# A change to a kernel

A Trainium2 kernel in raw Bass. Each change is traced through the code before it is run; then its result is given, and at the end why.

## The inputs

The reference program's inputs, by name, type and shape:

~~~text
L0_attn_a_x: float32 [4, 512, 128]
L0_attn_a_W: float32 [400, 128]
L0_attn_b_Wi: float32 [128, 128]
L0_attn_b_Wf: float32 [128, 128]
L0_attn_b_Wg: float32 [128, 128]
L0_attn_b_conv_i: float32 [128, 4]
L0_attn_b_conv_f: float32 [128, 4]
L0_attn_b_g_norm_weight: float32 [128]
L0_attn_b_Wo: float32 [128, 128]
L0_ffn_gate_w: float32 [8, 128]
L0_ffn_expert_bias: float32 [8]
L0_ffn_w1: float32 [8, 128, 352]
L0_ffn_w2: float32 [8, 352, 128]
L0_ffn_w3: float32 [8, 128, 352]
~~~

## The kernel

This version passes the check below. Parts that the changes do not touch are left out, as marked.

~~~python
from contextlib import ExitStack
import concourse.bass as bass
from concourse import mybir
F32 = mybir.dt.float32
BF16 = mybir.dt.bfloat16
I32 = mybir.dt.int32
U32 = mybir.dt.uint32
ALU = mybir.AluOpType
ACT = mybir.ActivationFunctionType
AX = mybir.AxisListType
ADD, SUB, MUL = ALU.add, ALU.subtract, ALU.mult
P = 128
B, T, C = 4, 512, 128
NT = B * T // P
TB = T // P
H, HS = 16, 8
VW = HS + 1
GH = 4
NG = H // GH
GROUPS = B * NG
NE, HID = 8, 352
# ... lines 22 to 24 left out
HT = NT // 2
JOBS = 23
ALL = 4 * JOBS
ROWS, OUTS = 12, 8
# ... lines 29 to 35 left out
UNITS = 10
PAIRS = UNITS // 2
def unit_plan():
    plan = []
    for r in range(0, GH, 2):
# ... lines 41 to 43 left out
def block_at(r, i, j):
    if i == j:
        return PLAN.index(("diag", r)), P * j
    if j == 1:
        return PLAN.index(("mid", r - r % 2)), 256 * (r % 2) + P * (i - 2)
    u = PLAN.index(("far", r))
    return (u, P * (i - 1)) if j == 0 else (u, 384)
def build(nc, x, W, Wi, Wf, Wg, conv_i, conv_f, gnw, Wo, gate_w, ebias, w1, w2, w3, out):
# ... lines 52 to 55 left out
    gates_d = nc.dram_tensor("gates", [B, 2, 3, H, T], BF16, kind="Internal").ap()
    yr_d = [nc.dram_tensor(f"token_out{m}", [(HT * TOPK + JOBS) * P, C], F32, kind="Internal").ap() for m in range(4)]
    with ExitStack() as ctx:
        def sb(name, shape, dt=F32):
            return ctx.enter_context(nc.sbuf_tensor(name, shape, dt))
        def sem(name):
            return ctx.enter_context(nc.semaphore(name))
# ... lines 63 to 72 left out
        io128 = sb("io128", [P, HT])
        carry1 = sb("carry1", [P, NE, HT])
        zeros = sb("zeros", [P, C])
        mhalf = sb("mhalf", [P, HT])
        iolane = sb("iolane", [P, P])
        idhi = sb("idhi", [P, 1])
        idlo = sb("idlo", [P, TOPK, HT])
        idpad = sb("idpad", [P, JOBS])
        ebt = sb("ebt", [P, NE])
        WT = sb("WT", [P, 3 * C + H])
        gwT = sb("gwT", [P, NE])
        xt = sb("xt", [P, NT, C])
        xh = sb("xh", [P, NT, C])
        xT = sb("xT", [P, NT * P])
        xs = xT[:, :].rearrange("p (i k c) -> p i k c", i=HT, k=TOPK)
        st6 = sb("st6", [P, NT, 6])
# ... lines 89 to 94 stand in the diff
        s_eb = sem("s_eb")
        s_dve = sem("s_dve")
        s_act = sem("s_act")
        s_pool = sem("s_pool")
# ... lines 99 to 104 stand in the diff
        count = {"dve": 0, "act": 0, "pool": 0}
        own = {"dve": (nc.vector, s_dve), "act": (nc.scalar, s_act), "pool": (nc.gpsimd, s_pool)}
        def link(ins, who="dve"):
            count[who] += 1
            engine, done = own[who]
            ins.then_inc(done, 1)
            engine.wait_ge(done, count[who])
        def bc(ap, shape):
            return ap.to_broadcast(shape)
        NORMS = [(1, 0), (1, 1), (1, 2), (1, 3), (2, 0), (2, 1), (3, 0), (3, 1), (2, 2), (2, 3), (3, 2), (3, 3)]
        def norm_number(n, b):
            return b if n == 0 else B + NORMS.index((n, b))
        def batch(b):
            return slice(TB * b, TB * b + TB)
        def norm_stats_half(hf):
            v = nc.vector
            t = slice(HT * hf, HT * hf + HT)
            for i in range(HT * hf, HT * hf + HT):
                ins = v.bn_stats(st6[:, i, :], xt[:, i, :])
            link(ins)
            for i in range(HT * hf, HT * hf + HT):
                ins = v.bn_aggr(mv[:, i, :], st6[:, i, :])
            link(ins)
            v.tensor_scalar(lnv[:, t], mv[:, t, 1], LN_EPS, None, ADD).then_inc(s_var, 1)
        def norm_root_half(hf):
            g = nc.gpsimd
            t = slice(HT * hf, HT * hf + HT)
            g.wait_ge(s_var, hf + 1)
            g.tensor_tensor(lnr[:, t], lnv[:, t], mhalf[:, :], ALU.pow).then_inc(s_std, 1)
        def norm_apply_half(hf):
            v = nc.vector
# ... lines 136 to 142 stand in the diff
            if n == 2:
                v.wait_ge(s_xm, b + 1)
            if n == 3:
                v.wait_ge(s_xr, TB * (b + 1))
# ... lines 147 to 169 stand in the diff
        def turn_scalar(n, b, bank):
            a = nc.scalar
            a.wait_ge(s_xTp, norm_number(n, b) + 1)
            stored = {1: hf_of(b), 2: 1 + hf_of(b), 3: 1 + hf_of(b)}.get(n, 0)
            if stored:
                a.wait_ge(s_xs, 32 * stored)
            a.activation(xT[:, 512 * b:512 * b + 512], ps[:, bank, :], ACT.Copy).then_inc(s_xT, 1)
        def hf_of(b):
            return b // 2
        L8 = sb("L8", [P, HT, NE])
        V8 = sb("V8", [P, HT, NE])
        Q8 = sb("Q8", [P, HT, NE])
        oh = sb("oh", [P, TOPK, HT, NE])
        m1 = sb("m1", [P, HT])
        m2 = sb("m2", [P, HT])
# ... lines 185 to 191 left out
        first = sb("first", [P, NE])
# ... lines 193 to 209 left out
        room = sb("room", [P, (2 * B + B) * T])
        qk = room[:, 0:2 * B * T].rearrange("p (n b t) -> p n b t", n=2, b=B)
        gk = room[0:3 * H, 2 * B * T:3 * B * T].bitcast(BF16).rearrange("r (b n t) -> r b n t", b=B, n=2)
        w13 = room[:, 0:NE * 2 * HID].rearrange("p (e m h) -> p e m h", e=NE, m=2)
        room2 = sb("room2", [P, 2 * 3 * T])
        part = room2[:, :].bitcast(BF16).rearrange("p (a n k t) -> p a n k t", a=2, n=2, k=3)
        rest = sb("rest", [P, 2, T])
        inlane = rest[:, :, :].rearrange("p n t -> p (n t)").bitcast(BF16).rearrange("p (r l) -> p r l", r=TOPK * HT)
        tiled = sb("tiled", [P, ROWS * C])
        rows = tiled[:, :].rearrange("p (n c) -> p n c", n=ROWS)
        def gate_keys(G, r):
            own, n = slice(96, 102), T // 2
            free = xh[own, (2 + G % 2) * TB:(3 + G % 2) * TB, :].rearrange("p i c -> p (i c)")
# ... lines 223 to 232 left out
        mx = asb("mx", [P, B, 2])
        mxa = asb("mxa", [P, B, 2])
        fs = asb("fs", [P, B])
        feps = asb("feps", [P, B])
        va = asb("va", [P, NT, H, VW])
        z = asb("z", [P, NT, H])
        az = asb("az", [P, NT, H])
        lg = asb("lg", [P, NT, H])
        Gt = asb("Gt", [P, B, TB, H])
        Ct = asb("Ct", [P, B, TB, H])
        dec = asb("dec", [P, B, NOFF, H])
        rowf = asb("rowf", [P, B, TB, H])
# ... lines 245 to 252 left out
        tmp = asb("tmp", [P, 3, GH, VW])
# ... lines 254 to 273 left out
        s_part = sem("s_part")
# ... lines 275 to 295 left out
        PARTS = 9
        STACKS = 16 * 7
        STORES = 16 * 9
        def proj_sync():
            sp = nc.sync
            for b in range(B):
                sp.dma_start(xt[:, TB * b:TB * b + TB, :], x_rows[:, TB * b:TB * b + TB, :]).then_inc(s_x, 16)
# ... lines 303 to 316 left out
        def keys_sync(G):
            sp, b = nc.sync, G // NG
            if G < 2:
                sp.wait_ge(s_vzp, 3 + G)
                for r in range(GH):
                    gates = gate_keys(G, r)[0:3].rearrange("p (n c) -> p n c", c=P)
                    sp.dma_start(gates, bc(onesb[0:3, :].unsqueeze(1), [3, gates.shape[1], P])).then_inc(s_keys[G], 16)
            else:
                sp.wait_ge(s_D, GH * (G - 1))
            for r in range(GH):
                sp.dma_start(gate_keys(G, r)[3:6], gates_d[b, 1, :, GH * (G % NG) + r, :]).then_inc(s_keys[G % 2], 16)
        def stack_sync(n):
            sp, b, half, slot = nc.sync, n // 2, n % 2, n % 2
            if half == 0:
                sp.wait_ge(s_part, PARTS * (b + 1))
# ... lines 332 to 334 left out
                for which, pieces in ((0, 3), (1, 5)):
                    for k in range(pieces):
                        sp.dma_start(parts_d[b % 2, which, :, k, :, :], part[:, b % 2, which, k % 3, :]).then_inc(s_store, 16)
# ... lines 338 to 340 left out
            if n >= 2:
                sp.wait_ge(s_S, PAIRS * 2 * (n - 1))
# ... lines 343 to 352 left out
        def const_pool():
            g = nc.gpsimd
            def part1(t, v):
                link(g.memset(t[:], v), who="pool")
# ... lines 357 to 367 left out
            link(g.memset(mhalf[:, :], -0.5), who="pool")
# ... lines 369 to 445 left out
        def proj_scalar(b):
            a = nc.scalar
            if b == 0:
                a.wait_ge(s_wT, 1)
                a.activation(WT[:, :], ps[:, 7, 0:3 * C + H], ACT.Copy).then_inc(s_wTc, 1)
                a.activation(gwT[:, :], ps[:, 7, 3 * C + H:3 * C + H + NE], ACT.Copy).then_inc(s_wTc, 1)
            turn_scalar(0, b, b % 2)
            for n in range(2):
                a.wait_ge(s_qkp, 2 * b + n + 1)
                a.activation(qk[:, n, b, :], ps[:, 2 + n, :], ACT.Copy).then_inc(s_qk, 1)
            a.wait_ge(s_vzp, b + 1)
            a.wait_ge(s_const, 6)
            for t in range(0, TB, 2):
                i = TB * b + t
                src = ps[:, 4 + t // 2, :].rearrange("p (n c) -> p n c", n=2)
                for k in range(2):
                    a.activation(va[:, i + k, :, 0:HS], src[:, k, 0:C].rearrange("p (h d) -> p h d", h=H), ACT.Copy)
                a.activation(z[:, i:i + 2, :], src[:, :, C:C + H], ACT.Copy).then_inc(s_vz, 1)
        def gates_scalar(hf):
# ... lines 465 to 467 left out
            link(a.activation(az[:, t], z[:, t], ACT.Abs), who="act")
            link(a.activation(az[:, t], az[:, t], ACT.Exp, scale=-1.0), who="act")
            a.activation(az[:, t], az[:, t], ACT.Ln, bias=1.0).then_inc(s_l, 1)
# ... lines 471 to 502 left out
        def gate_rows_vector(b):
# ... lines 504 to 507 left out
            v.tensor_scalar(gk[:, b, 1, :], gk[:, b, 0, :], -1.0, None, MUL).then_inc(s_gpart, 1)
        def bound_vector(hf):
            v = nc.vector
            for b in range(2 * hf, 2 * hf + 2):
                for n in range(2):
                    v.wait_ge(s_qk, 2 * b + n + 1)
                    v.tensor_reduce(mx[:, b, n:n + 1], qk[:, n, b, :], AX.X, ALU.max, apply_absolute_value=True).then_inc(s_mx, 1)
        def bound_scale_vector(hf):
# ... lines 516 to 518 left out
            link(v.tensor_scalar(mxa[:, b2, :], mxa[:, b2, :], 1e-8, None, MUL))
            link(v.tensor_tensor(fs[:, b2], mxa[:, b2, 0], mxa[:, b2, 1], MUL))
            link(v.tensor_scalar(fs[:, b2], fs[:, b2], 1e-20, 1e30, ALU.max, ALU.min))
            link(v.reciprocal(fs[:, b2], fs[:, b2]))
            link(v.tensor_scalar(fs[:, b2], fs[:, b2], 1.25, 1.0, MUL, ALU.min))
            v.tensor_scalar(feps[:, b2], fs[:, b2], LOG_EPS, None, MUL).then_inc(s_fs, 1)
        def parts_vector(b, step):
            v = nc.vector
            pt = part[:, b % 2]
            done = PARTS * b
            n = (step - 1) % 2
            if step == 0:
                if b >= 2:
                    v.wait_ge(s_store, STORES * (b - 1))
                v.tensor_scalar(qk[:, 0, b, :], qk[:, 0, b, :], fs[:, b:b + 1], None, MUL).then_inc(s_part, 1)
            elif step <= 2:
# ... lines 535 to 548 stand in the diff
                g.wait_ge(s_exp, 2 * (b // 2) + 2)
                g.wait_ge(s_vz, 2 * b + 2)
                if b >= 2:
                    g.wait_ge(s_pv, 2 * NG * (b - 1))
            j = OFF[n][1]
            g.tensor_tensor(vp[:, b % 2, n, :, :], va[:, TB * b + j, :, :],
                            bc(dec[:, b, n, :].unsqueeze(2), [P, H, VW]), MUL).then_inc(s_vp, 1)
        AT_OFF, AT_DIA = PAIRS + 3, PAIRS + 4
# ... lines 557 to 562 stand in the diff
                stage(G)
        def heads_of(p):
            return [PLAN[u][1] for u in (2 * p, 2 * p + 1) if PLAN[u][0] == "diag"]
        def scores_tensor(G, p):
            pe = nc.tensor
            b, g = divmod(G, NG)
            n, half = 2 * b + g // 2, g % 2
            slot = n % 2
            U = PAIRS * G + p
            if p == 0 and half == 0:
                pe.wait_ge(s_stack[slot], STACKS * (b + 1))
            if p == 0:
                pe.wait_ge(s_keys[G % 2], 16 * GH * (G // 2 + 2))
            if U >= 2:
                pe.wait_ge(s_A, U - 1)
            for u in (2 * p, 2 * p + 1):
# ... lines 579 to 594 left out
            for r in heads_of(p):
                hh = GH * G + r
                if hh:
                    pe.wait_ge(s_E, hh)
# ... lines 599 to 605 left out
        def off_sums_tensor(G):
            pe = nc.tensor
            b, g = divmod(G, NG)
            pe.wait_ge(s_vp, NOFF * (b + 1))
            pe.wait_ge(s_Q, PAIRS * (G + 1))
            if G:
                pe.wait_ge(s_Y, 2 * G - 1)
            for n, (i, j) in enumerate(OFF):
                for r in range(GH):
                    u, col = block_at(r, i, j)
                    ins = pe.matmul(ps[32 * r:32 * r + VW, BK_OFF, P * i:P * i + P], vp[:, b % 2, n, GH * g + r, :],
                                    PP[:, G % 2, u, col:col + P], start=(n == 0), stop=False, skip_group_check=True)
            ins.then_inc(s_pv, 1)
        def diagonal_sums_tensor(G):
            pe = nc.tensor
            b, g = divmod(G, NG)
            pe.wait_ge(s_PD, GH * (G + 1))
            if G:
                pe.wait_ge(s_Y, 2 * G)
            for j in range(TB):
                for r in range(GH):
                    u, col = block_at(r, j, j)
                    ins = pe.matmul(ps[32 * r:32 * r + VW, BK_DIA, P * j:P * j + P], va[:, TB * b + j, GH * g + r, :],
# ... lines 629 to 637 left out
        def heads_tensor():
            pe = nc.tensor
            pe.wait_ge(s_gT, B)
            pe.wait_ge(s_vz, 2 * B)
# ... lines 642 to 644 left out
            for U in range(LAST):
                if U < PAIRS * GROUPS:
                    scores_tensor(*divmod(U, PAIRS))
# ... lines 648 to 652 left out
                if U in TAIL:
                    job_tensor(TAIL.index(U))
        def heads_vector():
            v = nc.vector
            v.wait_ge(s_vz, 2 * B)
            for k in (BK_OFF, BK_DIA):
                v.memset(ps[:, k, :], 0.0).then_inc(s_zb, 1)
            for U in range(LAST):
                if U < PAIRS * GROUPS:
                    v.wait_ge(s_S, U + 1)
                    if U >= 3:
                        v.wait_ge(s_Q, U - 2)
                    bank = BK_S + 2 * (U % 2)
                    v.tensor_scalar(A[:, U % 3, :].bitcast(I32), ps[:, bank:bank + 2, :].rearrange("p k t -> p (k t)").bitcast(I32),
                                    0x7fffffff, None, ALU.bitwise_and).then_inc(s_A, 1)
# ... lines 668 to 675 stand in the diff
        def combine_vector(G, part2):
            v = nc.vector
            b, g = divmod(G, NG)
            v.wait_ge(s_OT, 2 * G + 1 + part2)
            turned = ps[:, BK_DIA if part2 else BK_OFF, :].rearrange("p (k r c) -> p k r c", r=GH, c=32)[:, :, :, 0:VW]
            hs = slice(GH * g, GH * g + GH)
            if not part2:
                v.tensor_tensor(tmp[:], turned[:, 0:3], bc(rowf[:, b, 1:TB, hs].unsqueeze(3), [P, 3, GH, VW]), MUL).then_inc(s_Y, 1)
                return
            v.wait_ge(s_Y, 2 * G + 1)
# ... lines 686 to 694 stand in the diff
        def square_scalar(G, p):
            a = nc.scalar
            U = PAIRS * G + p
            a.wait_ge(s_A, U + 1)
            if G >= 2 and p == 0:
                a.wait_ge(s_pv, 2 * (G - 1))
            a.activation(PP[:, G % 2, 2 * p:2 * p + 2, :].rearrange("p k t -> p (k t)"), A[:, U % 3, :], ACT.Square,
                         bias=feps[:, G // NG:G // NG + 1]).then_inc(s_Q, 1)
        def gate_scalar(G, r):
            a = nc.scalar
            hh = GH * G + r
            a.wait_ge(s_D, hh + 1)
            if hh >= 4:
                a.wait_ge(s_PD, hh - 3)
            a.activation(E[:, hh % 4, :], ps[:, BK_D, :], ACT.Exp).then_inc(s_E, 1)
        def take_sums_scalar(G, diagonal):
            a = nc.scalar
            a.wait_ge(s_pv, 2 * G + 1 + diagonal)
            if G:
                a.wait_ge(s_OT, 2 * G - 1 + diagonal)
            if diagonal:
                a.activation(OT[:, 3:7, :].rearrange("p k t -> p (k t)"), ps[:, BK_DIA, :], ACT.Copy).then_inc(s_Od, 1)
            else:
                a.activation(OT[:, 0:3, :].rearrange("p k t -> p (k t)"), ps[:, BK_OFF, P:512], ACT.Copy).then_inc(s_Oo, 1)
        def heads_scalar():
            a = nc.scalar
            a.wait_ge(s_fs, 2)
            for U in range(LAST):
                prepare_heads_scalar(U, True)
                if U < PAIRS * GROUPS:
                    G, p = divmod(U, PAIRS)
# ... lines 726 to 731 stand in the diff
                if U in TAIL:
                    job_scalar(TAIL.index(U))
        def heads_pool():
            g = nc.gpsimd
            for G in range(GROUPS):
                for r in range(GH):
                    u = PLAN.index(("diag", r))
                    hh = GH * G + r
                    g.wait_ge(s_E, hh + 1)
                    g.wait_ge(s_Q, PAIRS * G + u // 2 + 1)
                    w = PP[:, G % 2, u, :]
                    g.tensor_tensor(w, w, E[:, hh % 4, :], MUL).then_inc(s_PD, 1)
                    prepare_heads_pool(hh)
                    n = GH * (G % NG) + r - GH - 2
                    if 0 <= n < NOFF and G // NG + 1 < B:
                        decayed_pool(G // NG + 1, n)
# ... lines 748 to 766 left out
        msq = sb("msq", [P, B, TB])
        rms = sb("rms", [P, B, TB])
# ... lines 769 to 784 left out
        s_row = [sem(f"s_row{k}") for k in range(ROWS)]
# ... lines 786 to 797 left out
        s_cf = sem("s_cf")
        s_fg = sem("s_fg")
        s_ci = sem("s_ci")
        s_gnh = sem("s_gnh")
        s_raw = sem("s_raw")
        s_th = sem("s_th")
        s_si = sem("s_si")
        s_sg = sem("s_sg")
        s_u = sem("s_u")
        s_rec = sem("s_rec")
        s_og = sem("s_og")
        s_sq = sem("s_sq")
        s_ho = sem("s_ho")
        s_ms = sem("s_ms")
        s_rt = sem("s_rt")
# ... lines 813 to 822 stand in the diff
        def later(first, scale):
            at = {'add x': (0, 1), 'stats x': (1, 2), 'apply x': (2, 3), 'turn x': (3, 4), 'project': (4, 6), 'taps': (4, 6),
                  'conv f': (4, 7), 'tanh': (5, 8), 'conv i': (5, 8), 'gate': (5, 8), 'silu': (6, 9), 'recur': (6, 9),
                  'squares': (7, 10), 'finish': (8, 10), 'means': (8, 10), 'out': (10, 11),
                  'stats y': (10, 12), 'apply y': (11, 13), 'turn y': (12, 14),
                  'logits': 15, 'softmax': 15, 'exp': 15, 'top': 16, 'first': 16, 'second': 17, 'ranks': 18, 'weigh': 17,
                  'scale': scale, 'slots': 18, 'spread': 19, 'lanes': (19, 20), 'number': 20, 'ids': 20, 'experts': 20,
                  'root x': (-2, -1), 'rms': (6, 8), 'root y': (8, 10)}
            return {k: tuple(n + first for n in slots) if type(slots) is tuple else slots + first for k, slots in at.items()}
        IN_LATER = {1: later(3, (17, 18)), 2: later(1, (18, 19))}
        LAST_SLOT = {0: JOBS, 1: 24, 2: JOBS, 3: JOBS}
        ADDS_IN_LAST = (4, 5)
        X_USES = [("turn", 1, 0), ("turn", 1, 1), ("logits", 0), ("ranks", 0), ("number", 0), ("turn", 1, 2), ("turn", 1, 3),
                  ("logits", 1), ("ranks", 1), ("number", 1)]
        for m in (1, 2):
            X_USES += [("turn", 2, 2 * m - 2), ("turn", 2, 2 * m - 1), ("gate", 2 * m - 2), ("gate", 2 * m - 1), ("means", 2 * m - 2), ("means", 2 * m - 1),
                       ("turn", 3, 2 * m - 2), ("turn", 3, 2 * m - 1), ("logits", m + 1), ("ranks", m + 1), ("number", m + 1)]
        def bank_x_tensor(*which):
            n = X_USES.index(which)
# ... lines 842 to 844 left out
            if kind == "turn":
                nc.tensor.wait_ge(s_xT, norm_number(*X_USES[n - 1][1:]) + 1)
# ... lines 847 to 850 left out
            else:
                nc.tensor.wait_ge({"logits": s_rd, "ranks": s_rk, "number": s_id}[kind], k + 1)
# ... lines 853 to 855 left out
        def weights_sync():
            sp = nc.sync
            sp.wait_ge(s_part, PARTS * B)
            sp.wait_ge(s_store, STORES * B)
# ... lines 860 to 863 left out
        def prepare_tensor(m, stage):
            pe = nc.tensor
            n, hf = 1 + 2 * (m // 2), m % 2
            if stage == "logits":
                pe.wait_ge(s_xT, norm_number(n, 2 * hf + 1) + 1)
                bank_x_tensor("logits", m)
# ... lines 870 to 873 left out
            if stage == "ranks":
                pe.wait_ge(s_M, m + 1)
                bank_x_tensor("ranks", m)
# ... lines 877 to 879 left out
            if stage == "number":
                bank_x_tensor("number", m)
# ... lines 882 to 888 left out
        def prepare_scalar(m, stage):
            a = nc.scalar
            if stage == "exp":
                a.wait_ge(s_rd, m + 1)
                a.activation(L8[:], L8[:], ACT.Exp).then_inc(s_re, 1)
            if stage == "high":
                a.wait_ge(s_eq, m + 1)
                a.activation(injobid[:, :, 0, :], injob[:], ACT.Copy, scale=idhi[:, 0:1]).then_inc(s_in, 1)
        def scale_scalar(m, part2):
# ... lines 898 to 900 left out
            for i in range(TB * part2, TB * part2 + TB):
                for k in range(TOPK):
                    ins = a.activation(xs[:, i, k, :], xh[:, HT * hf + i, :], ACT.Copy, scale=wts[:, k, i:i + 1])
            ins.then_inc(s_scaled, 1)
        def prepare_vector(m, stage):
# ... lines 906 to 913 left out
            if stage == "softmax":
# ... lines 915 to 921 left out
            if stage == "top":
# ... lines 923 to 925 left out
                link(v.tensor_tensor(L8[:], L8[:], e8(m1[:, :]), MUL))
                link(v.tensor_tensor(V8[:], L8[:], bc(ebt[:, :].unsqueeze(1), [P, HT, NE]), ADD))
            for k in range(TOPK):
                if stage != ("first", "second")[k]:
# ... lines 930 to 932 left out
                link(v.tensor_tensor(Q8[:], Q8[:], iom(), MUL))
                link(v.tensor_reduce(m2[:, :], Q8[:], AX.X, ALU.min))
                link(v.tensor_tensor(oh[:, k], iom(), e8(m2[:, :]), ALU.is_equal))
                if k == 0:
                    link(v.scalar_tensor_tensor(V8[:], oh[:, 0], NEG, V8[:], MUL, ADD))
                else:
                    v.tensor_tensor(chosen[:], oh[:, 0], oh[:, 1], ADD).then_inc(s_M, 1)
            if stage == "weigh":
                link(v.tensor_tensor(Q16[:], oh[:], both(L8[:]), MUL))
                v.tensor_reduce(wts[:], Q16[:], AX.X, ADD).then_inc(s_wts, 1)
                v.wait_ge(s_wts, m + 1)
            if stage == "slots":
# ... lines 945 to 947 left out
                link(v.tensor_copy(totE[:], tot))
                link(v.tensor_tensor_scan(cumE[:].rearrange("p e t -> p (e t)"), carry1[:].rearrange("p e t -> p (e t)"),
                                          totE[:].rearrange("p e t -> p (e t)"), 0.0, MUL, ADD))
                link(v.tensor_tensor(cmp16[:], bc(cumE[:, :, HT - 1:HT], [P, NE, HT]), bc(io128[:, :].unsqueeze(1), [P, NE, HT]), ALU.is_gt))
                link(v.tensor_reduce(tiles[:, :], cmp16[:], AX.X, ADD))
                link(v.tensor_tensor_scan(ends[:, :], ones[:, 0:NE], tiles[:, :], 0.0, MUL, ADD))
                link(v.tensor_tensor(first[:, :], ends[:, :], tiles[:, :], SUB))
                link(v.tensor_tensor(cumE[:], cumE[:], totE[:], SUB))
                link(v.scalar_tensor_tensor(cumE[:], bc(first[:, :].unsqueeze(2), [P, NE, HT]), float(P), cumE[:], MUL, ADD))
                v.tensor_tensor(base[:], rank, cumE[:].rearrange("p e t -> p t e"), ADD).then_inc(s_rk, 1)
                v.wait_ge(s_rk, m + 1)
            if stage == "spread":
                link(v.tensor_tensor(Q16[:], oh[:], both(base[:]), MUL))
                link(v.tensor_reduce(slotf[:], Q16[:], AX.X, ADD))
                link(v.tensor_copy(sloti[:], slotf[:]))
# ... lines 963 to 968 stand in the diff
                v.wait_ge(s_eq, m + 1)
                v.tensor_tensor(injobid[:, :, 1, :], injob[:], bc(idlo[:].rearrange("p k t -> p (k t)").unsqueeze(2), wide), MUL).then_inc(s_in, 1)
            for k in range(TOPK):
                if stage != f"lanes{k}":
                    continue
                half = [P, HT, P]
                v.tensor_tensor(inlane[:, HT * k:HT * k + HT, :], bc(iolane[:, :].unsqueeze(1), half),
                                bc(lane[:, k, :].unsqueeze(2), half), ALU.is_equal).then_inc(s_lane, 1)
            if stage == "ids":
                v.wait_ge(s_idp, m + 1)
                link(v.tensor_copy(idh[:, :], ps[:, BK_X, 0:JOBS]))
                link(v.tensor_tensor(idf[:, :], ps[:, BK_X, JOBS:2 * JOBS], idh[:, :], ADD))
                link(v.scalar_tensor_tensor(padf[:, :], idf[:, :], 0.0, idpad[:, :], ALU.is_equal, MUL))
                link(v.scalar_tensor_tensor(idf[:, :], idf[:, :], -float(TOPK * HT), padf[:, :], ADD, ADD))
                link(v.tensor_copy(id_out[:, hf, :], idf[:, :]))
                v.tensor_scalar(id_in[:, hf, :], idf[:, :], float(TOPK * HT * P - 1), None, ALU.min).then_inc(s_id, 1)
            if stage == "experts":
                link(v.tensor_tensor(cmpj[:], bc(iojob[:, :].unsqueeze(2), [P, JOBS, NE]), bc(ends[:, :].unsqueeze(1), [P, JOBS, NE]), ALU.is_ge))
# ... lines 987 to 993 stand in the diff
                    turn_x_tensor(1, b)
            for stage in ("logits", "ranks", "number"):
                if U == IN_HEADS[stage]:
                    prepare_tensor(0, stage)
        def prepare_heads_scalar(U, exp):
            if exp and U == IN_HEADS["exp"]:
# ... lines 1000 to 1005 stand in the diff
            for b in range(3):
                if not exp and U + 1 == IN_HEADS[f"turn{b}"]:
# ... lines 1008 to 1025 stand in the diff
            for k in range(2):
                sp.wait_ge(s_scaled, 2 * m + k + 1)
                sp.dma_start(flat[:, TB * k:TB * k + TB], xs[:, TB * k:TB * k + TB]).then_inc(s_xs, 16)
        def gather_pool(J):
            g = nc.gpsimd
            m, s = divmod(J, JOBS)
            if s == 0:
                g.wait_ge(s_id, m + 1)
                g.wait_ge(s_xs, 32 * (m + 1))
            if J == 0:
                g.wait_ge(s_store, STORES * B)
            if J >= ROWS:
                g.wait_ge(s_tp, turns(J - ROWS))
            g.indirect_dma_start(rows[:, J % ROWS, :], None, xs_d[m],
                                 bass.IndirectOffsetOnAxis(ap=id_in[:, m % 2, s:s + 1], axis=0)).then_inc(s_row[J % ROWS], 16)
        def return_pool(J):
            g = nc.gpsimd
            m, s = divmod(J, JOBS)
# ... lines 1044 to 1056 left out
        def add_vector(layer, b):
# ... lines 1058 to 1061 left out
            v.tensor_tensor(xt[:, batch(b), :], xt[:, batch(b), :], y[:, :, 0, :], ADD).then_inc(s_xm, 1)
        def steps(m, t):
            return (JOBS + 2) * m + t + 2
        def turns(J):
            m, s = divmod(J, JOBS)
            return steps(m, s - 1)
        def turn_tensor_step(m, t):
# ... lines 1069 to 1077 left out
            if t + 1 < JOBS:
                J = JOBS * m + t + 1
                pe.wait_ge(s_row[J % ROWS], 16 * (J // ROWS + 1))
                ins = pe.transpose(ps[:, BK_R, 3 * P:4 * P], rows[:, J % ROWS, :], ident[:, :])
            ins.then_inc(s_tp, 1)
        def turn_scalar_step(m, t):
# ... lines 1084 to 1091 left out
            a.activation(turned[:, n % 2, c0:c1, :].rearrange("p c l -> p (c l)"), ps[:, BK_R, P * c0:P * c1], ACT.Copy).then_inc(s_t, 1)
        experts = {}
        def load_expert(J):
            m, s = divmod(J, JOBS)
            experts[J] = nc.tensor.value_load(job_expert[0:1, m % 2, s:s + 1], min_val=0, max_val=NE - 1)
        def up_tensor(J):
            pe = nc.tensor
            m, s = divmod(J, JOBS)
# ... lines 1100 to 1102 left out
            e = experts[J]
# ... lines 1104 to 1112 left out
        def down_tensor(J):
            pe = nc.tensor
            m, s = divmod(J, JOBS)
            n = steps(m, s + 1)
            e = experts[J]
# ... lines 1118 to 1124 left out
        def job_tensor(J):
            pe = nc.tensor
            m, s = divmod(J, JOBS)
            if J == 0:
                pe.wait_ge(s_ww, 16 * 5)
                pe.wait_ge(s_A, PAIRS * GROUPS)
                pe.wait_ge(s_E, GROUPS * GH)
# ... lines 1132 to 1145 left out
        def between_tensor(m, s):
# ... lines 1147 to 1166 left out
            for stage in ("logits", "ranks", "number"):
                if s == at[stage]:
                    prepare_tensor(m + 1, stage)
# ... lines 1170 to 1175 left out
        def take_out_scalar(J):
# ... lines 1177 to 1180 left out
            a.activation(ysb[:, J % OUTS, :], ps[:, BK_Y, 0:P], ACT.Copy).then_inc(s_y, 1)
        def job_scalar(J):
            m, s = divmod(J, JOBS)
# ... lines 1184 to 1196 left out
        def between_scalar(m, s):
# ... lines 1198 to 1221 left out
            if s == at["exp"]:
                prepare_scalar(m + 1, "exp")
            if s == at["spread"]:
                prepare_scalar(m + 1, "high")
            for k in range(2):
                if s == at["scale"][k]:
                    scale_scalar(m + 1, k)
        def mix_vector(J):
            v = nc.vector
            m, s = divmod(J, JOBS)
            v.wait_ge(s_silu, J + 1)
            v.wait_ge(s_AB, 2 * J + 2)
            if J >= 2:
                v.wait_ge(s_tp, steps(*divmod(J - 2, JOBS)) + 1)
            v.tensor_tensor(hid[:, J % 2, 0:HID], silu[:, J % 2, :], ps[:, BK_B + J % 2, 0:HID], MUL).then_inc(s_hid, 1)
        def job_vector(J):
            v = nc.vector
            m, s = divmod(J, JOBS)
            if J == 0:
                v.wait_ge(s_D, GROUPS * GH)
# ... lines 1242 to 1247 left out
        def between_vector(m, s):
            if m == 0:
                at = IN_FIRST
                if s == at["stats"]:
                    norm_stats(1, 3)
                if s == at["apply"]:
                    norm_apply(1, 3)
                if s == at["taps"]:
                    norm_weight_vector()
            elif m < 3:
                at = IN_LATER[m]
                for k in range(2):
                    b = 2 * m - 2 + k
                    if s == at["apply x"][k]:
                        norm_apply(2, b)
                    if s == at["add x"][k]:
                        add_vector(0, b)
                    if s == at["stats x"][k]:
                        norm_stats(2, b)
# ... lines 1267 to 1274 left out
                    if s == at["gate"][k]:
                        gate_vector(b)
                for k in range(2):
                    b = 2 * m - 2 + k
                    if s == at["out"][k]:
                        output_vector(b)
                    if s == at["stats y"][k]:
                        norm_stats(3, b)
                    if s == at["apply y"][k]:
                        norm_apply(3, b)
                    if s == at["means"][k]:
                        means_vector(b)
            else:
                for k in range(2):
                    if s == ADDS_IN_LAST[k]:
# ... lines 1290 to 1296 stand in the diff
            sp = nc.sync
            sp.wait_ge(s_S, PAIRS * GROUPS)
            sp.wait_ge(s_D, GROUPS * GH)
            for k, w in enumerate((Wf, Wi, Wg)):
                sp.dma_start(win[:, k, :], w).then_inc(s_wh, 16)
            sp.dma_start(wout[:, :], Wo).then_inc(s_wh, 16)
            for k, w in enumerate((conv_f, conv_i)):
                sp.dma_start(cw[:, k, :], w).then_inc(s_wh, 16)
            sp.dma_start(gn[:, :], gnw.rearrange("(d a) -> d a", a=1)).then_inc(s_wh, 16)
        def norm_weight_vector():
            v = nc.vector
            v.wait_ge(s_wh, 16 * 7)
            v.tensor_scalar(gnh[:, :], gn[:, :], -0.5, None, MUL).then_inc(s_gnh, 1)
        def project_tensor(b):
            pe = nc.tensor
            pe.wait_ge(s_xT, norm_number(2, b) + 1)
# ... lines 1313 to 1322 left out
        def taps_scalar(b):
# ... lines 1324 to 1329 left out
            for k, (bank, to) in enumerate(((BK_F, fg), (BK_I, ui))):
                a.wait_ge(s_raw, 3 * b + k + 1)
                a.activation(to[:, b % 2, :], ps[:, bank, :], ACT.Copy, scale=cw[:, k, CONV_K - 1:CONV_K]).then_inc(s_tap, 1)
            a.wait_ge(s_raw, 3 * b + 3)
            a.activation(sg[:, b % 2, :], ps[:, BK_X, :], ACT.Silu).then_inc(s_sg, 1)
        def conv_vector(b, k):
            v = nc.vector
            bank, to, done = ((BK_F, fg, s_cf), (BK_I, ui, s_ci))[k]
            v.wait_ge(s_tap, 2 * b + k + 1)
            for d in range(1, CONV_K):
                tap = cw[:, k, CONV_K - 1 - d:CONV_K - d]
                ins = v.scalar_tensor_tensor(to[:, b % 2, d:T], ps[:, bank, 0:T - d], tap, to[:, b % 2, d:T], MUL, ADD)
                if d < CONV_K - 1:
                    link(ins)
            ins.then_inc(done, 1)
        def tanh_scalar(b):
            a = nc.scalar
            a.wait_ge(s_cf, b + 1)
            a.activation(th[:, b % 2, :], fg[:, b % 2, :], ACT.Tanh, scale=0.5).then_inc(s_th, 1)
# ... lines 1349 to 1352 left out
        def gate_vector(b):
            v = nc.vector
            v.wait_ge(s_th, b + 1)
            v.tensor_scalar(fg[:, b % 2, :], th[:, b % 2, :], 0.5, 0.5, MUL, ADD).then_inc(s_fg, 1)
        def recur_vector(b):
# ... lines 1358 to 1360 left out
            v.scalar_tensor_tensor(ui[:, b % 2, :], th[:, b % 2, :], 1.0, si[:, b % 2, :], SUB, MUL).then_inc(s_u, 1)
# ... lines 1362 to 1364 left out
            v.tensor_tensor_scan(rec[:, b % 2, :], fg[:, b % 2, :], ui[:, b % 2, :], 0.0, MUL, ADD).then_inc(s_rec, 1)
# ... lines 1366 to 1371 left out
            v.scalar_tensor_tensor(og[:, b % 2, :], rec[:, b % 2, :], gnh[:, 0:1], sg[:, b % 2, :], MUL, MUL).then_inc(s_og, 1)
        def squares_scalar(b):
# ... lines 1374 to 1377 left out
            a.activation(osq[:, b % 2, :], rec[:, b % 2, :], ACT.Square, scale=0.5).then_inc(s_sq, 1)
# ... lines 1379 to 1392 left out
        def means_vector(b):
            v = nc.vector
            v.wait_ge(s_ho, b + 1)
            v.tensor_scalar(msq[:, b, :], ps[:, BK_X, 0:TB], 1.0 / C, LN_EPS, MUL, ADD).then_inc(s_ms, 1)
        def rms_pool(b):
            g = nc.gpsimd
            g.wait_ge(s_ms, b + 1)
            g.tensor_tensor(rms[:, b, :], msq[:, b, :], mhalf[:, 0:TB], ALU.pow).then_inc(s_rt, 1)
        def output_vector(b):
            v = nc.vector
            v.wait_ge(s_rt, b + 1)
            for t in range(TB):
                i = TB * b + t
                v.scalar_tensor_tensor(xt[:, i, :], ps[:, out_bank(b), P * t:P * t + P], rms[:, b, t:t + 1], xt[:, i, :], MUL, ADD).then_inc(s_xr, 1)
# ... lines 1407 to 1420 left out
        def fetch_behind(J):
            m, s = divmod(J, JOBS)
            return (J - ROWS, max(17 + s // 2, J - 9), max(2 * JOBS - 1, J - 9), max(3 * JOBS - 3 + s // 2, J - 9))[m]
        def jobs_pool():
            fetched = ROWS
            for J in range(ALL):
                m, s = divmod(J, JOBS)
# ... lines 1428 to 1431 left out
                while fetched < ALL and J >= fetch_behind(fetched):
                    gather_pool(fetched)
# ... lines 1434 to 1436 left out
        def _(sp):
# ... lines 1438 to 1440 left out
            for n in range(2 * B):
                if n == 2 * B - 1:
# ... lines 1443 to 1446 left out
            scaled_sync(1)
            back_sync(0, 0)
            back_sync(0, 1)
            scaled_sync(2)
            back_sync(0, 2)
            back_sync(0, 3)
            scaled_sync(3)
            for b in range(B):
                back_sync(1, b)
                if b % 2:
                    for b2 in (b - 1, b):
                        sp.wait_ge(s_xm, B + b2 + 1)
                        sp.dma_start(out_rows[:, batch(b2), :], xt[:, batch(b2), :]).then_inc(s_out, 16)
            sp.wait_ge(s_out, 16 * B)
        @block.gpsimd
# ... lines 1462 to 1468 stand in the diff
            proj_scalar(0)
            proj_scalar(1)
            gates_scalar(0)
            proj_scalar(2)
            proj_scalar(3)
            gates_scalar(1)
            decays_scalar(0)
            decays_scalar(1)
            heads_scalar()
            for J in range(len(TAIL), ALL):
                job_scalar(J)
        @block.tensor
        def _(pe):
            weights_tensor()
            for b in range(3):
# ... lines 1484 to 1493 left out
        def _(v):
# ... lines 1495 to 1500 left out
            for k in range(PARTS):
# ... lines 1502 to 1518 left out
def kernel(**inputs):
# ... lines 1520 to 1529 left out
    args.append(nc.dram_tensor("out_0_dram", (B, T, C), F32, kind="ExternalOutput").ap())
# ... lines 1531 to 1533 left out
~~~

## The check

Each version is built for the chip and then run in the instruction-level simulator with its race detector on. The run must end, and the outputs must be finite and agree with the reference within bounds. A version can fail by a data race, a semaphore race, a deadlock, NaN or inf, wrong values, a read of memory that it has not written, or a refusal by the build. The simulator fills memory that was never written with NaN and refuses most reads of bytes that still belong to an earlier tile. The race detector takes semaphore waits and drains, with what follows from them, as order. Queue order serves between TensorE's matmuls and transposes, except in the row-tile case below; on another engine it does not order a compute instruction's write after an earlier compute instruction's read, whatever the distance. It also counts as data races, when nothing orders them, two engines on one PSUM bank and 32-partition quadrant, reads included; two matmuls from different row tiles of one tiling mode into one bank and quadrant; and two Pool instructions in which different Q7 cores both read or both write the same 16 partitions, the cores being counted from each operand's start partition. A wait on an engine's compute instruction covers its earlier compute instructions. Most reads of SBUF or PSUM bytes last written under another tensor's name are refused, padding included.

## Change 1, to the kernel above

~~~diff
--- before.py
+++ after.py
@@ -89,6 +89,8 @@
         mv = sb("mv", [P, NT, 2])
         lnv = sb("lnv", [P, NT])
         lnr = sb("lnr", [P, NT])
+        mneg = sb("mneg", [P, NT])
+        shift = sb("shift", [P, NT])
         s_const = sem("s_const")
         s_x = sem("s_x")
         s_w = sem("s_w")
@@ -99,6 +101,7 @@
         s_var = sem("s_var")
         s_std = sem("s_std")
         s_norm = sem("s_norm")
+        s_nact = sem("s_nact")
         s_xTp = sem("s_xTp")
         s_xT = sem("s_xT")
         s_out = sem("s_out")
@@ -136,7 +139,12 @@
             v.wait_ge(s_std, hf + 1)
             for i in range(HT * hf, HT * hf + HT):
                 v.tensor_scalar(xh[:, i, :], xt[:, i, :], mv[:, i, 0:1], lnr[:, i:i + 1], SUB, MUL).then_inc(s_norm, 1)
+        def by_scalar(n, b):
+            return n == 1 and b < 3
         def norm_stats(n, b):
+            norm_sums(n, b)
+            norm_moments(n, b)
+        def norm_sums(n, b):
             v = nc.vector
             if n == 1:
                 v.wait_ge(s_xa, b + 1)
@@ -147,23 +155,40 @@
             for i in range(TB * b, TB * b + TB):
                 ins = v.bn_stats(st6[:, i, :], xt[:, i, :])
             link(ins)
+        def norm_moments(n, b):
+            v = nc.vector
             for i in range(TB * b, TB * b + TB):
                 ins = v.bn_aggr(mv[:, i, :], st6[:, i, :])
             link(ins)
+            if by_scalar(n, b):
+                link(v.tensor_scalar(mneg[:, batch(b)], mv[:, batch(b), 0], -1.0, None, MUL))
             v.tensor_scalar(lnv[:, batch(b)], mv[:, batch(b), 1], LN_EPS, None, ADD).then_inc(s_var, 1)
         def norm_root(n, b):
             g = nc.gpsimd
             g.wait_ge(s_var, 2 + NORMS.index((n, b)) + 1)
-            g.tensor_tensor(lnr[:, batch(b)], lnv[:, batch(b)], mhalf[:, 0:TB], ALU.pow).then_inc(s_std, 1)
+            ins = g.tensor_tensor(lnr[:, batch(b)], lnv[:, batch(b)], mhalf[:, 0:TB], ALU.pow)
+            if by_scalar(n, b):
+                link(ins, who="pool")
+                ins = g.tensor_tensor(shift[:, batch(b)], mneg[:, batch(b)], lnr[:, batch(b)], MUL)
+            ins.then_inc(s_std, 1)
         def norm_apply(n, b):
             v = nc.vector
             v.wait_ge(s_xTp, norm_number(n - 1, b) + 1)
             v.wait_ge(s_std, 2 + NORMS.index((n, b)) + 1)
             for i in range(TB * b, TB * b + TB):
                 v.tensor_scalar(xh[:, i, :], xt[:, i, :], mv[:, i, 0:1], lnr[:, i:i + 1], SUB, MUL).then_inc(s_norm, 1)
+        def norm_scalar(b, k):
+            a = nc.scalar
+            a.wait_ge(s_xTp, norm_number(0, b) + 1)
+            a.wait_ge(s_std, 2 + NORMS.index((1, b)) + 1)
+            for i in range(TB * b + 2 * k, TB * b + 2 * k + 2):
+                a.activation(xh[:, i, :], xt[:, i, :], ACT.Identity, bias=shift[:, i:i + 1], scale=lnr[:, i:i + 1]).then_inc(s_nact, 1)
         def turn_tensor(n, b, bank):
             pe = nc.tensor
-            pe.wait_ge(s_norm, TB * (norm_number(n, b) + 1))
+            if by_scalar(n, b):
+                pe.wait_ge(s_nact, TB * (b + 1))
+            else:
+                pe.wait_ge(s_norm, TB * (norm_number(n, b) + 1 - (0 if n == 0 else 3)))
             for k in range(TB):
                 ins = pe.transpose(ps[:, bank, P * k:P * k + P], xh[:, TB * b + k, :], ident[:, :])
             ins.then_inc(s_xTp, 1)
@@ -535,14 +560,19 @@
                 v.wait_ge(s_part, done + 1)
                 v.tensor_copy(pt[:, n, 0, :], qk[:, n, b, :]).then_inc(s_part, 1)
             elif step <= 4:
-                v.wait_ge(s_part, done + step - 1)
+                v.wait_ge(s_part, done + 3)
                 v.tensor_tensor(rest[:, n, :], qk[:, n, b, :], pt[:, n, 0, :], SUB).then_inc(s_part, 1)
             elif step <= 6:
-                v.wait_ge(s_part, done + step - 1)
+                v.wait_ge(s_part, done + 5)
                 v.tensor_copy(pt[:, n, 1, :], rest[:, n, :]).then_inc(s_part, 1)
             else:
-                v.wait_ge(s_part, done + step - 1)
+                v.wait_ge(s_part, done + 7)
                 v.tensor_tensor(pt[:, n, 2, :], rest[:, n, :], pt[:, n, 1, :], SUB).then_inc(s_part, 1)
+        def parts_scalar(b, step):
+            a = nc.scalar
+            n, k = (step - 1) % 2, step // 5
+            a.wait_ge(s_part, PARTS * b + (5 if k else 1))
+            a.activation(part[:, b % 2, n, k, :], rest[:, n, :] if k else qk[:, n, b, :], ACT.Copy).then_inc(s_part, 1)
         def decayed_pool(b, n):
             g = nc.gpsimd
             if n == 0:
@@ -557,6 +587,7 @@
         AT_TAKE_OFF, AT_TAKE_DIA = PAIRS + 2, PAIRS + 3
         AT_TURN_OFF, AT_TURN_DIA = 2 * PAIRS + 1, 2 * PAIRS + 2
         LAST = PAIRS * (GROUPS + 1) + 4
+        AT_NORMAL = (8, 9, 10)
         def at(U, offset, stage):
             G, n = divmod(U - offset, PAIRS)
             if 0 <= G < GROUPS and n == 0:
@@ -668,8 +699,10 @@
                 at(U, AT_TURN_OFF, lambda G: combine_vector(G, False))
                 at(U, AT_TURN_DIA, lambda G: combine_vector(G, True))
                 b, k = divmod(U, PAIRS * NG)
-                if b + 1 < B and k < PARTS:
+                if b + 1 < B and k in (0, 3, 4, 7, 8):
                     parts_vector(b + 1, k)
+                if b and k in AT_NORMAL:
+                    normal_vector(b - 1, AT_NORMAL.index(k))
                 prepare_heads_vector(U)
                 if U in TAIL:
                     job_vector(TAIL.index(U))
@@ -686,9 +719,16 @@
             link(v.tensor_copy(YS[:, 0, hs, :], turned[:, 0]))
             v.tensor_tensor(YS[:, 1:TB, hs, :], turned[:, 1:4], tmp[:], ADD).then_inc(s_Y, 1)
             v.wait_ge(s_Y, 2 * G + 2)
-            if g == NG - 1:
+            if g == NG - 1 and b == B - 1:
+                for n in range(3):
+                    normal_vector(b, n)
+        def normal_vector(b, n):
+            v = nc.vector
+            if n == 0:
                 link(v.reciprocal(rn[:, :, :], YS[:, :, :, HS]))
+            if n == 1:
                 link(v.tensor_tensor(YS[:, :, :, 0:HS], YS[:, :, :, 0:HS], bc(rn[:, :, :].unsqueeze(3), [P, TB, H, HS]), MUL))
+            if n == 2:
                 xb = xt[:, TB * b:TB * b + TB, :].rearrange("p t (h d) -> p t h d", h=H)
                 v.tensor_tensor(xb, xb, YS[:, :, :, 0:HS], ADD).then_inc(s_xa, 1)
                 v.wait_ge(s_xa, b + 1)
@@ -726,6 +766,9 @@
                     for r in heads_of(p):
                         gate_scalar(G, r)
                     square_scalar(G, p)
+                b, k = divmod(U, PAIRS * NG)
+                if b + 1 < B and k in (1, 2, 5, 6):
+                    parts_scalar(b + 1, k)
                 at(U, AT_TAKE_OFF, lambda G: take_sums_scalar(G, False))
                 at(U, AT_TAKE_DIA, lambda G: take_sums_scalar(G, True))
                 prepare_heads_scalar(U, False)
@@ -813,10 +856,13 @@
         s_xr = sem("s_xr")
         BK_A, BK_B, BK_R, BK_Y, BK_F, BK_I, BK_X = 0, 1, 3, 4, 5, 6, 7
         TAIL = [81, 83, 85, 87]
-        IN_HEADS = {'stats0': 28, 'apply0': 32, 'turn0': 34, 'stats1': 48, 'apply1': 51, 'turn1': 53, 'logits': 54,
-                    'softmax': 55, 'exp': 56, 'top': 57, 'first': 58, 'second': 59, 'ranks': 60, 'weigh': 60, 'scale0': 61,
-                    'scale1': 62, 'slots': 61, 'spread': 62, 'high': 62, 'lanes0': 63, 'lanes1': 63, 'number': 64, 'ids': 65, 'experts': 66, 'stats2': 68, 'apply2': 77, 'turn2': 79}
-        ROOTS_IN_HEADS = {24: 0, 40: 1, 56: 2}
+        IN_HEADS = {'sums0': 31, 'moments0': 32, 'apply0': (34, 35), 'turn0': 37, 'sums1': 51, 'moments1': 52, 'apply1': (54, 55),
+                    'turn1': 57, 'logits': 58,
+                    'softmax': 59, 'exp': 60, 'top': 61, 'first': 62, 'second': 63, 'ranks': 64, 'weigh': 64, 'scale0': 65,
+                    'scale1': 66, 'slots': 65, 'spread': 66, 'spread2': 67, 'high': 67, 'lanes0': 67, 'lanes1': 68, 'number': 69,
+                    'ids': 70, 'experts': 71, 'sums2': 71, 'moments2': 73, 'apply2': (77, 78), 'turn2': 80}
+        FIRST_FETCH = 58
+        ROOTS_IN_HEADS = {26: 0, 42: 1, 59: 2}
         IN_FIRST = {'stats': 4, 'apply': 5, 'turn': 6, 'logits': 7, 'softmax': 8, 'exp': 8, 'top': 9, 'first': 10, 'second': 11,
                     'ranks': 12, 'weigh': 12, 'scale': (12, 13), 'slots': 13, 'spread': 14, 'lanes': (15, 16), 'number': 17,
                     'ids': 17, 'experts': 18, 'taps': 19}
@@ -963,6 +1009,7 @@
                 link(v.tensor_scalar(jobi[:], sloti[:], 7, None, ALU.logical_shift_right))
                 link(v.tensor_copy(jobof[:], jobi[:]))
                 link(v.scalar_tensor_tensor(lane[:], jobof[:], -float(P), slotf[:], MUL, ADD))
+            if stage == "spread2":
                 flat = jobof[:].rearrange("p k t -> p (k t)")
                 wide = [P, TOPK * HT, JOBS]
                 v.tensor_tensor(injob[:], bc(iojob[:, :].unsqueeze(1), wide), bc(flat.unsqueeze(2), wide), ALU.is_equal).then_inc(s_eq, 1)
@@ -987,7 +1034,7 @@
                 link(v.tensor_reduce(jobf[:, :], cmpj[:], AX.X, ADD))
                 link(v.tensor_scalar(jobf[:, :], jobf[:, :], float(NE - 1), None, ALU.min))
                 v.tensor_copy(job_expert[:, hf, :], jobf[:, :]).then_inc(s_job, 1)
-        VECTOR_STAGES = ("softmax", "top", "first", "second", "weigh", "slots", "spread", "lanes0", "lanes1", "ids", "experts")
+        VECTOR_STAGES = ("softmax", "top", "first", "second", "weigh", "slots", "spread", "spread2", "lanes0", "lanes1", "ids", "experts")
         def prepare_heads_tensor(U):
             for b in range(3):
                 if U == IN_HEADS[f"turn{b}"]:
@@ -1000,6 +1047,9 @@
                 prepare_scalar(0, "exp")
             if exp and U == IN_HEADS["high"] + 1:
                 prepare_scalar(0, "high")
+            for b in range(3):
+                if not exp and U in IN_HEADS[f"apply{b}"]:
+                    norm_scalar(b, IN_HEADS[f"apply{b}"].index(U))
             for k in range(2):
                 if exp and U == IN_HEADS[f"scale{k}"]:
                     scale_scalar(0, k)
@@ -1008,18 +1058,18 @@
                     turn_scalar(1, b, BK_X)
         def prepare_heads_vector(U):
             for b in range(3):
-                if U == IN_HEADS[f"stats{b}"]:
-                    norm_stats(1, b)
-                if U == IN_HEADS[f"apply{b}"]:
-                    norm_apply(1, b)
+                if U == IN_HEADS[f"sums{b}"]:
+                    norm_sums(1, b)
+                if U == IN_HEADS[f"moments{b}"]:
+                    norm_moments(1, b)
             for stage in VECTOR_STAGES:
                 if U == IN_HEADS[stage]:
                     prepare_vector(0, stage)
         def prepare_heads_pool(hh):
             if hh in ROOTS_IN_HEADS:
                 norm_root(1, ROOTS_IN_HEADS[hh])
-            if hh >= GROUPS * GH - ROWS + 1:
-                gather_pool(hh - (GROUPS * GH - ROWS + 1))
+            if hh >= FIRST_FETCH:
+                gather_pool(hh - FIRST_FETCH)
         def scaled_sync(m):
             sp = nc.sync
             flat = xs_d[m].rearrange("(p i k) c -> p i k c", p=P, i=HT)
@@ -1290,7 +1340,7 @@
                         add_vector(1, k)
                 return
             for stage in VECTOR_STAGES:
-                place = at["lanes"][int(stage[-1])] if stage[:-1] == "lanes" else at[stage]
+                place = at["spread"] if stage == "spread2" else at["lanes"][int(stage[-1])] if stage[:-1] == "lanes" else at[stage]
                 if s == place:
                     prepare_vector(m + 1, stage)
         def rec_sync():
@@ -1462,7 +1512,8 @@
         def _(g):
             const_pool()
             heads_pool()
-            gather_pool(ROWS - 1)
+            for J in range(GROUPS * GH - FIRST_FETCH, ROWS):
+                gather_pool(J)
             jobs_pool()
         @block.scalar
         def _(a):
~~~

### Trace

1. The diff, in order.
- New tiles `mneg` and `shift` (64 B per partition each), new semaphore `s_nact`.
- `norm_stats` splits into `norm_sums` and `norm_moments`; for n=1, b<3 the latter also writes `mneg`.
- `norm_root` adds a Pool multiply into `shift`; `norm_scalar` writes `xh` on ScalarE; `turn_tensor` waits on `s_nact`, or on `s_norm` less 3 batches.
- `parts_vector` waits become 3/5/7; `parts_scalar` takes steps 1, 2, 5, 6 in the heads loop.
- The normalisation leaves `combine_vector` for `normal_vector` at k = 8, 9, 10.
- `IN_HEADS`, `FIRST_FETCH`, `ROOTS_IN_HEADS` are retimed; `spread2` is split off; gathers start at hh 58.

2. `s_part`, now incremented by two engines. For b=1, done=9: DVE step 0 at U=0 gives 10. ACT steps 1 and 2 wait for 10 and give 12. DVE steps 3 and 4 wait `done + 3` = 12 and give 14. ACT steps 5 and 6 wait 14 and give 16; DVE 7 and 8 wait 16 and give 18. Can another increment meet a wait early? Each threshold needs every earlier step, and step 0 of the next b follows on DVE after the wait for `done + 7`. No. The b=0 call still runs all nine on DVE and its waits are the same sums.

3. Memory of the parts. ACT overwrites `part[:, 0]` for b=2; the store wait is in DVE step 0, and ACT's wait for 19 carries it. `rest` rewritten by step 3 of the next b: DVE has waited for ACT's step 5 and 6 reads through `done + 7`. `inlane` reuses `rest` at U=67, long after b=3's parts at U=40 to 48.

4. Could ACT and DVE block each other? DVE at U=20b+3 needs ACT U=20b+2, which needs `s_A` of that U, earlier on DVE. ACT at U=20b+5 needs DVE's step 4 at U=20b+4. No cycle.

5. `normal_vector` timing. The last group of batch b-1 has G=4b-1, so its second combine is at U=5(4b-1)+12=20b+7. Normalising runs at 20b+8, +9, +10. The next write of `YS` is the second combine of G=4b at 20b+12; n=2 ends with `v.wait_ge(s_xa, b + 1)`, ordering that write after the read. Batch 3 ends at U=87 inside `combine_vector`.

6. LAST=89, and U=88 gives divmod (4, 8), so `normal_vector(3, 0)` runs a second time. Is that harmful? It recomputes `rn` from `YS[..., HS]`, a column that the multiply leaves alone, and nothing printed reads `rn` afterwards. n=1 would be U=89, outside the loop. Stray but harmless, unless an unseen tile shares those bytes.

7. Norm 1, b=0. `s_xa`=1 comes at U=30, sums at 31, moments at 32. `mneg` is linked before `lnv` increments `s_var` to 3. Pool at hh=26 (G=6, U 30 to 34) waits 3, writes `lnr`, links, then `shift`, then `s_std`=3. PD of hh 26 precedes the root; ACT first needs PD 28 at hh 31 in G=7, U≥35, so DVE reaches U=32 freely. ACT `norm_scalar` at the end of U=34 and 35 waits for 3; E and Q of group 6 were issued by then. b=1: 50, 51, 52, hh 42, 54/55. b=2: 70, 71, 73, hh 59, 77/78. Same shape.

8. `s_nact` counts 4 per batch: 4, 8, 12 as `TB * (b + 1)`. For (1,3), norm_number is 7 and 4*(8-3)=20; `s_norm` has 16 from norm 0 plus 4. Later norms continue by 4.

9. `xh` hazards. For b=2, `gate_keys` uses `xh[96:102]` of even groups; the last is G=14, read by TensorE by U=74. At U=77 ACT has waited `s_A` 78, whose DVE instruction waited `s_S` 78, which covers those reads. Norm 0's transposes are covered by `s_xTp`. `scale_scalar` reads `xh` on ACT: the write is ordered by `s_nact`, the transpose, then `s_xTp` in `turn_scalar`.

10. `lnr` is now read by ACT. The next root for that batch waits a `s_var` made after adds that depend on the MoE results, hence after the transposes. Operands: fp32 [P,1] bias and scale are legal for ACTIVATE; the Trainium skill's ScalarE page lists identity among the fillers in every table set.

11. Turn waits. ACT at the end of U=36 waits for TensorE's turn at U=37, as the sums already do one step ahead. Would TensorE at U=37 need a later E? Only if p=2 held two diag units, since the second waits `s_E` of the first. p=2 holds units 4 and 5, the end of one r pair's five and the start of the next's. The plan lines are left out; no printed line shows two. At U=80 (turn2) no scores remain.

12. Preparation: turn1 57, logits 58, softmax 59, exp 60, top 61, first 62, second 63, ranks 64, slots 65, spread 66, spread2 67, high on ACT at 68, lanes 67/68, number 69, ids 70, experts 71. Each consumer follows its producer. In `VECTOR_STAGES` `spread2` follows `spread`; jobs map it to `at["spread"]`. `X_USES` order holds: 37, 57, 58, 64, 69, 80.

13. Gathers: hh 58 issues J=0, waiting `s_id` 1 (U=70) and `s_xs` 32 (scales at U=65, 66). ACT's hh 63 needs PD 60, after that. hh 58 to 63 give J 0 to 5, then 6 to 11 follow; `fetched` starts at 12. The SP lines for n=7 are left out, but stack 7 is first needed at U=70, after the scales.

14. No printed line yields a fault. The riskiest new access is ACT's write of `xh` batch 2 over key rows, closed by `a.wait_ge(s_A, U + 1)`; the residual risk is the unseen plan order and aliases. The forecast is that it passes.

Verdict before the run: it passes the check (chance of passing: 82 in 100).

### Result

The version passed the check. It also gave the right result on a Trainium2 chip.

## Why change 1 passed

A near version failed with a semaphore race:

~~~text
SemaphoreRace: DVE (I-10628) waits for semaphore $132 s_part >= 12, which can be met by Activation (I-1500) (incremented it to 12) and also by DVE (I-10623) (incremented it to 13): on hardware the wait may pass after either.
~~~

From that version to this one:

~~~diff
--- before.py
+++ after.py
@@ -561,16 +561,16 @@
                 v.tensor_copy(pt[:, n, 0, :], qk[:, n, b, :]).then_inc(s_part, 1)
             elif step <= 4:
-                v.wait_ge(s_part, done + step - 1)
+                v.wait_ge(s_part, done + 3)
                 v.tensor_tensor(rest[:, n, :], qk[:, n, b, :], pt[:, n, 0, :], SUB).then_inc(s_part, 1)
             elif step <= 6:
-                v.wait_ge(s_part, done + step - 1)
+                v.wait_ge(s_part, done + 5)
                 v.tensor_copy(pt[:, n, 1, :], rest[:, n, :]).then_inc(s_part, 1)
             else:
-                v.wait_ge(s_part, done + step - 1)
+                v.wait_ge(s_part, done + 7)
                 v.tensor_tensor(pt[:, n, 2, :], rest[:, n, :], pt[:, n, 1, :], SUB).then_inc(s_part, 1)
         def parts_scalar(b, step):
             a = nc.scalar
             n, k = (step - 1) % 2, step // 5
-            a.wait_ge(s_part, PARTS * b + step)
+            a.wait_ge(s_part, PARTS * b + (5 if k else 1))
             a.activation(part[:, b % 2, n, k, :], rest[:, n, :] if k else qk[:, n, b, :], ACT.Copy).then_inc(s_part, 1)
         def decayed_pool(b, n):
~~~

The riskiest point is `s_part`, which DVE and ScalarE now both increment. For b=1, `done` is 9 and step 0 makes it 10. ScalarE's steps 1 and 2 both wait for 10 and bring it to 12. DVE's step 3 waits for `done + 3` = 12, so it cannot add its own increment before both copies are counted. Step 4 waits for 12 too, and only steps 0, 1 and 2 can have made that value. The same holds at 14 for ScalarE's steps 5 and 6, and at 16 for DVE's steps 7 and 8.

In the near version step 3 waited for `done + step - 1` = 11, which step 0 and ScalarE's step 1 already supply. Step 3's increment then ran unordered with that of ScalarE's step 2. Step 4's wait for 12 could be met by either, as the message says (Activation to 12, DVE to 13; likely step 2 and step 3 of b=1). Step 4 reads `pt[:, 1, 0, :]`, which step 2 writes, so it could have read unfinished data.

The old kernel had the same `done + step - 1` waits, but all nine increments came from one engine in step order. The rule comes from the message: a wait that different unordered increments can meet is a race.

The trace in hindsight. The forecast was right. Step 2 decided it: it ran the values 10, 12, 14, 16, 18 through both engines and asked whether another increment could meet a wait early. That is the hazard the near version hit, and the thresholds recount correctly.

Recounted: U=20b+7 for the last combine, 20 for norm (1,3) on `s_norm`, 78 on `s_A` at U=77, and J 0 to 5 from hh 58 to 63.

Step 11 rested on left-out plan lines for what p=2 holds, and step 13 on left-out SP lines for n=7. The run shows that neither deadlocks. The stray `normal_vector(3, 0)` at U=88 in step 6 is confirmed harmless to the outputs.

To carry over. When steps counted on one semaphore are split between two engines, recompute each wait so that no increment still unordered with the awaited one can reach its threshold; a one-per-step count that was sound on one engine need not survive the split.
